# A change to a kernel

A Trainium2 kernel in Tile for eight cores. Each change is traced through the code before it is run; then its result is given, and at the end why.

## The inputs

From the reference program:

~~~python
kernel_name = 'mk_adj_resnorm_d4_adj_r2_82d9f9'
~~~

The reference program's inputs, by name, type and shape, before any split over the cores:

~~~text
x: bfloat16 [4096, 64]
adj: bfloat16 [4096, 4096]
L0_gnn_weight: bfloat16 [64, 64]
L0_gnn_bias: bfloat16 [64]
L1_gnn_W1: bfloat16 [64, 64]
L1_gnn_wih1: bfloat16 [192, 64]
L1_gnn_whh1: bfloat16 [192, 64]
L1_gnn_bih1: bfloat16 [192]
L1_gnn_bhh1: bfloat16 [192]
L1_gnn_W2: bfloat16 [64, 64]
L1_gnn_wih2: bfloat16 [192, 64]
L1_gnn_whh2: bfloat16 [192, 64]
L1_gnn_bih2: bfloat16 [192]
L1_gnn_bhh2: bfloat16 [192]
L2_gnn_W: bfloat16 [64, 64]
L3_gnn_W: bfloat16 [64, 128]
~~~

## The kernel

This version passes the check below.

~~~python
import ml_dtypes
import numpy as np
import concourse.bass as bass
import concourse.tile as tile
from concourse import mybir
DT = mybir.dt
ALU = mybir.AluOpType
AF = mybir.ActivationFunctionType
AX = mybir.AxisListType
ET = mybir.EngineType
NB = 8
CUT = 100.0
EPS = 1e-5
def input_shard_spec():
    return {"adj": (("core_a", "core_b", "hbm"), None)}
def kernel(tc, ins, outs):
    nc = tc.nc
    bf, f32, i16 = DT.bfloat16, DT.float32, DT.int16
    x, adj = ins["x"], ins["adj"]
    out = outs[0]
    pe = nc.tensor
    eye = np.eye(128, dtype=np.float32)
    tri = np.zeros((128, 128), dtype=np.float32)
    for p in range(128):
        tri[p, :p] = -128.0
    cen = np.kron(np.eye(2), np.eye(64) - 1.0 / 64.0).astype(np.float32)
    sel = np.zeros((128, 512), dtype=np.float32)
    for row, slot in ((0, 0), (1, 1), (2, 2), (3, 0), (4, 1), (5, 3)):
        sel[row, 128 * slot : 128 * slot + 128] = 1.0
    consts_np = np.concatenate(
        [eye, tri, np.full((128, 128), -128.0, np.float32), -128.0 * eye, cen, sel], axis=1
    ).astype(ml_dtypes.bfloat16)
    consts_d = nc.inline_tensor(consts_np, name="consts_np")
    with (
        tc.sbuf_pool(name="big", bufs=1) as big,
        tc.sbuf_pool(name="l0", bufs=5) as l0,
        tc.sbuf_pool(name="l0g", bufs=8) as l0g,
        tc.sbuf_pool(name="lw", bufs=2) as lw,
        tc.psum_pool(name="ps", bufs=1) as psp,
    ):
        banks = [psp.tile([128, 512], f32, name=f"bank{i}") for i in range(8)]
        consts = big.tile([128, 1152], bf, name="consts")
        ident = consts[:, 0:128]
        triw = consts[:, 128:256]
        onesw = consts[:, 256:384]
        m128 = consts[:, 384:512]
        cenw = consts[:, 512:640]
        selw = consts[:, 640:1152]
        nc.scalar.preload_act_table(AF.Abs_reciprocal_sqrt)
        xall = big.tile([128, NB, 256], bf, name="xall")
        adjr = [big.tile([128, 4, 512], bf, name=f"adjr{a}") for a in range(NB)]
        adjv = adj[:, :].rearrange("(p q) c -> p q c", q=4)
        sync_order = tc.manual_schedule(engines={ET.SP})
        sync_order.__enter__()
        nc.sync.dma_start(out=consts[:, 0:512], in_=consts_d[:, 0:512])
        def load_adj(a):
            nc.sync.dma_start(out=adjr[a][:], in_=adjv[:, :, 512 * a : 512 * a + 512])
        load_adj(7)
        load_adj(6)
        nc.sync.dma_start(out=consts[:, 512:1152], in_=consts_d[:, 512:1152])
        nc.sync.dma_start(out=xall[:], in_=x[:, :].rearrange("(a p t) f -> p a (t f)", a=NB, p=128))
        load_adj(5)
        xown = big.tile([128, 4, 64], bf, name="xown")
        pid = nc.gpsimd.partition_id()
        nc.gpsimd.dma_start(
            out=xown[:], in_=x[bass.ds(pid * 512, 512), :].rearrange("(p t) f -> p t f", t=4)
        )
        zt = big.tile([128, 512], bf, name="zt")
        nc.vector.memset(zt[:], 0.0)
        ones64 = big.tile([128, 64], bf, name="ones64")
        nc.vector.memset(ones64[:], 1.0)
        epst = big.tile([128, 1], f32, name="epst")
        nc.vector.memset(epst[:], EPS)
        gath = [[big.tile([128, NB, 128], bf, name=f"gath{k}{c}") for c in range(2)] for k in range(5)]
        adjT = [big.tile([128, 4, 512], bf, name=f"adjT{a}") for a in range(NB)]
        def bd_load(name, n, src):
            t = big.tile([128, n, 128], bf, name=name)
            nc.gpsimd.memset(t[:], 0.0)
            for h in range(2):
                s = slice(64 * h, 64 * h + 64)
                nc.sync.dma_start(out=t[s, :, s], in_=src)
            return t
        one = lambda w: w[:, :].unsqueeze(1)
        w0 = bd_load("w0", 1, one(ins["L0_gnn_weight"]))
        w2 = bd_load("w2", 1, one(ins["L2_gnn_W"]))
        load_adj(4)
        w3 = bd_load("w3", 2, ins["L3_gnn_W"][:, :].rearrange("o (s f) -> o s f", s=2))
        b0 = big.tile([128, 1], f32, name="b0")
        b0r = big.tile([128, 1], bf, name="b0r")
        for h in range(2):
            nc.sync.dma_start(
                out=b0r[64 * h : 64 * h + 64, :], in_=ins["L0_gnn_bias"][:].rearrange("(f o) -> f o", o=1)
            )
        nc.gpsimd.tensor_copy(b0[:], b0r[:])
        load_adj(3)
        gru_in = []
        for k in (1, 2):
            wih = bd_load(f"wih{k}", 3, ins[f"L1_gnn_wih{k}"][:, :].rearrange("(g o) f -> o g f", g=3))
            whh = bd_load(f"whh{k}", 3, ins[f"L1_gnn_whh{k}"][:, :].rearrange("(g o) f -> o g f", g=3))
            load_adj(4 - 2 * k)
            wd = bd_load(f"W{k}", 1, one(ins[f"L1_gnn_W{k}"]))
            bt = big.tile([128, 2, 64], bf, name=f"bt{k}")
            nc.gpsimd.memset(bt[:], 0.0)
            for i, nm in ((0, "bih"), (3, "bhh")):
                for h in range(2):
                    nc.sync.dma_start(
                        out=bt[i : i + 3, h, :], in_=ins[f"L1_gnn_{nm}{k}"][:].rearrange("(g f) -> g f", g=3)
                    )
            if k == 1:
                load_adj(1)
            gru_in.append((wd, wih, whh, bt))
        sync_order.__exit__(None, None, None)
        def bview(i, n):
            return banks[i][:].bitcast(bf)[:, 0:n]
        def mm(o, lhsT, rhs, start, stop):
            pe.matmul(o, lhsT=lhsT, rhs=rhs, start=start, stop=stop, skip_group_check=True)
        w02T = big.tile([128, 256], bf, name="w02T")
        w02c = big.tile([128, 256], bf, name="w02c")
        w0c, w2c = w02c[:, 0:128], w02c[:, 128:256]
        w3c = big.tile([128, 2, 128], bf, name="w3c")
        gru = []
        prep = []
        def prep_a():
            ps = bview(7, 256)
            pe.transpose(ps[:, 0:128], w0[:, 0, :], ident)
            pe.transpose(ps[:, 128:256], w2[:, 0, :], ident)
            nc.vector.tensor_copy(w02T[:], ps)
        def prep_b():
            ps = banks[7][:, 0:256]
            mm(ps[:, 0:128], w02T[:, 0:128], cenw, True, True)
            mm(ps[:, 128:256], w02T[:, 128:256], cenw, True, True)
            nc.vector.tensor_copy(w02c[:], ps)
        def prep_c():
            ps = banks[7][:, 0:256]
            mm(ps[:, 0:128], w3[:, 0, :], cenw, True, True)
            mm(ps[:, 128:256], w3[:, 1, :], cenw, True, True)
            nc.vector.tensor_tensor(w3c[:, 0, :], ps[:, 0:128], cenw, op=ALU.add)
            nc.vector.tensor_copy(w3c[:, 1, :], ps[:, 128:256])
        prep += [prep_a, prep_b, prep_c]
        for k in range(2):
            wd, wih, whh, bt = gru_in[k]
            wihT = big.tile([128, 384], bf, name=f"wihT{k}")
            wh = big.tile([128, 3, 128], bf, name=f"wh{k}")
            WT = big.tile([128, 128], bf, name=f"WT{k}")
            wi = big.tile([128, 3, 128], bf, name=f"wi{k}")
            gru.append((wi, wh, bt))
            def p1(wih=wih, wihT=wihT):
                ps = bview(7, 384)
                for g in range(3):
                    pe.transpose(ps[:, 128 * g : 128 * g + 128], wih[:, g, :], ident)
                nc.vector.tensor_copy(wihT[:], ps)
            def p2(whh=whh, wh=wh):
                ps = bview(7, 384)
                for g in range(3):
                    pe.transpose(ps[:, 128 * g : 128 * g + 128], whh[:, g, :], ident)
                nc.scalar.copy(wh[:].rearrange("p g o -> p (g o)"), ps)
            def p3(wd=wd, WT=WT):
                ps = bview(7, 128)
                pe.transpose(ps, wd[:, 0, :], ident)
                nc.vector.tensor_copy(WT[:], ps)
            def p4(WT=WT, wihT=wihT, wi=wi):
                ps = banks[7][:, 0:384]
                mm(ps, WT[:], wihT[:], True, True)
                nc.scalar.copy(wi[:].rearrange("p g o -> p (g o)"), ps)
            prep += [p1, p2, p3, p4]
        vl0 = l0.tile([128, 512], bf, name="vl")
        nc.gpsimd.memset(vl0[:], 0.0)
        nc.gpsimd.memset(vl0[0:1, :], -CUT)
        vl = {0: vl0}
        M, S2, V, W, G = {}, {}, {}, {}, {}
        agg0 = banks[5][:, 0:256]
        def tr(k, t):
            a = NB - 1 - k
            i = (2 * k + t // 2) % 3
            if t == 0:
                M[k] = l0.tile([128, 4, 512], bf, name="m")
                S2[k] = l0.tile([128, 2, 512], bf, name="s2")
                V[k] = l0.tile([128, 512], bf, name="v")
                W[k] = l0.tile([128, 4, 512], i16, name="w")
            pt = bview(i, 1024).rearrange("p (t n) -> p t n", t=2)
            for q in range(4):
                o = 256 * (q % 2) + 128 * (q // 2)
                pe.transpose(pt[:, t % 2, o : o + 128], adjr[a][:, q, t::4], ident)
            if t % 2 == 1:
                dst = adjT[a][:, t - 1 : t + 1, :]
                if t == 3 and k % 2 == 0:
                    nc.vector.tensor_copy(dst, pt)
                else:
                    nc.scalar.copy(dst, pt)
        def mask(k, tp):
            a = NB - 1 - k
            m = M[k]
            nc.vector.tensor_scalar(
                m[:, 2 * tp : 2 * tp + 2, :], adjT[a][:, 2 * tp : 2 * tp + 2, :], 0.0, None, op0=ALU.not_equal
            )
            nc.vector.tensor_tensor(S2[k][:, tp, :], m[:, 2 * tp, :], m[:, 2 * tp + 1, :], op=ALU.add)
            if tp == 1:
                eng = nc.vector if k in (0, NB - 1) else nc.gpsimd
                eng.tensor_tensor(V[k][:], S2[k][:, 0, :], S2[k][:, 1, :], op=ALU.add)
                if k < NB - 1:
                    vl[k + 1] = l0.tile([128, 512], bf, name="vl")
                    nc.gpsimd.tensor_tensor(vl[k + 1][:], vl[k][:], V[k][:], op=ALU.add)
        def chain(k, t, bank, base):
            ch = banks[bank][:]
            if base:
                mm(ch, onesw, vl[k][:], True, False)
                mm(ch, triw, V[k][:], False, True)
                if t == 1:
                    mm(ch, m128, S2[k][:, 1, :], False, True)
            else:
                mm(ch, m128, M[k][:, t + 1, :], False, True)
            if t != 0:
                G[k, t] = l0g.tile([128, 512], i16, name="g")
                nc.scalar.activation(G[k, t][:], ch, AF.Relu)
        def gate(k, t, bank):
            if t != 0:
                nc.vector.tensor_tensor(
                    W[k][:, t, :].bitcast(bf), G[k, t][:].bitcast(bf), M[k][:, t, :], op=ALU.mult
                )
            else:
                nc.vector.scalar_tensor_tensor(
                    W[k][:, t, :], banks[bank][:], 0.0, M[k][:, t, :], op0=ALU.max, op1=ALU.mult
                )
        def agg(k):
            a = NB - 1 - k
            for t in reversed(range(4)):
                for h in range(2):
                    mm(
                        agg0[64 * h : 64 * h + 64, :], xall[:, a, 64 * t : 64 * t + 64],
                        W[k][:, t, 256 * h : 256 * h + 256].bitcast(bf),
                        k == 0 and t == 3, k == NB - 1 and t == 0,
                    )
        CH = (3, 4, 6)
        order = {ET.PE, ET.Activation, ET.DVE}
        with tc.manual_schedule(engines=order):
            for _ in range(5):
                mm(banks[7][:], zt[:, 0:128], zt[:], True, True)
            for t in range(4):
                tr(0, t)
            mask(0, 0)
            mask(0, 1)
            for t in range(4):
                tr(1, t)
            mask(1, 0)
            steps = {}
            for k in range(6):
                for i in range(4):
                    steps[4 * k + 3 * i] = [(k, 3 - i, CH[k % 3], i == 0)]
            b6, b7 = (3, 1), (4, 2)
            for u, st in (
                (24, [(6, 3, b6[0], True)]),
                (25, [(6, 1, b6[1], True)]),
                (27, [(6, 2, b6[0], False)]),
                (28, [(6, 0, b6[1], False), (7, 3, b7[0], True)]),
                (29, [(7, 1, b7[1], True)]),
                (30, [(7, 2, b7[0], False)]),
                (31, [(7, 0, b7[1], False)]),
            ):
                steps[u] = steps.get(u, []) + st
            late = {u: [] for u in range(40)}
            for u, st in steps.items():
                for k, t, bank, base in st:
                    late[u + (1 if t == 0 or u >= 24 else 2)].append((k, t, bank))
            aggs = {4 * k + 12: k for k in range(5)} | {31: 5, 32: 6, 33: 7}
            for u in range(34):
                for st in steps.get(u, []):
                    chain(*st)
                for st in late[u]:
                    gate(*st)
                if u in aggs:
                    agg(aggs[u])
                kk, t = u // 4 + 2, u % 4
                if kk < NB:
                    tr(kk, t)
                if t == 0 and kk - 1 < NB:
                    mask(kk - 1, 1)
                if t == 3 and kk < NB:
                    mask(kk, 0)
                if u >= 19 and prep:
                    prep.pop(0)()
        PN, TF, GT, AG = (4, 6), (4, 6), (2, 3), (0, 1)
        DPS = 7
        cs = [slice(0, 128), slice(128, 256)]
        with (
            tc.collective(
                replica_groups=[list(range(8))], shared_outs=[g[:] for gg in gath for g in gg], sems=10
            ) as cc,
            tc.manual_schedule(engines={ET.PE}),
        ):
            pairs = [(a, t) for a in range(NB) for t in range(4)]
            left = list(pairs)
            def fill(n):
                for _ in range(n):
                    if left:
                        a, t = left.pop(0)
                        for h in range(2):
                            mm(
                                banks[DPS][64 * h : 64 * h + 64, 0:256], ones64[:],
                                adjT[a][:, t, 256 * h : 256 * h + 256], (a, t) == (0, 0), not left,
                            )
                    else:
                        mm(banks[5][:, 0:256], zt[:, 0:128], zt[:, 0:256], True, True)
            def pn(c):
                return banks[PN[c]][:, 0:128]
            def tf(c, i=0):
                return banks[TF[c]][:].bitcast(bf)[:, 512 + 128 * i : 640 + 128 * i]
            def gt(c, i):
                return banks[GT[c]][:, 128 * i : 128 * i + 128]
            def ag(c):
                return banks[AG[c]][:, 0:128]
            def to_feat(node, c, dst, i=0, eng=None):
                pe.transpose(tf(c, i), node, ident)
                nc.scalar.copy(dst, tf(c, i))
            def layer_norm(c, outs_):
                ss = lw.tile([128, 2], f32, name=f"ss{c}")
                for h in range(2):
                    sq = lw.tile([128, 64], bf, name=f"sq{c}{h}")
                    v = pn(c)[:, 64 * h : 64 * h + 64]
                    nc.scalar.activation(sq[:], v, AF.Square, accum_out=ss[:, h : h + 1])
                rs = lw.tile([128, 2], f32, name=f"rs{c}")
                nc.scalar.activation(rs[:], ss[:], AF.Abs_reciprocal_sqrt, bias=epst[:], scale=1.0 / 64.0)
                pv = pn(c).rearrange("p (h f) -> p h f", h=2)
                for o, ex in outs_:
                    sc = rs
                    if ex is not None:
                        sc = lw.tile([128, 2], f32, name=f"rse{c}")
                        nc.vector.tensor_tensor(sc[:], rs[:], ex, op=ALU.mult)
                    nc.vector.tensor_tensor(
                        o.rearrange("p (h f) -> p h f", h=2), pv,
                        sc[:].unsqueeze(2).to_broadcast([128, 2, 64]), op=ALU.mult,
                    )
            def send(k, c, payload):
                cc.remote_dma_broadcast_einops(
                    gath[k][c][:], payload, remote_sem=cc.sems[2 * k + c], repeat="R p f -> S p R f"
                )
            def recv(k):
                for c in range(2):
                    cc.wait_inc(cc.sems[2 * k + c], 16, acquire=[gath[k][c][:]])
            def spmm(k, p, c, start, stop, part=range(NB)):
                for a in part:
                    for t in range(2):
                        for h in range(2):
                            mm(
                                ag(c)[64 * h : 64 * h + 64, :], gath[k][p][:, a, 64 * t : 64 * t + 64],
                                adjT[a][:, 2 * p + t, 256 * h + 128 * c : 256 * h + 128 * c + 128],
                                start and (a, t) == (0, 0), stop and (a, t) == (NB - 1, 1),
                            )
            def node(name):
                return big.tile([128, 2, 128], bf, name=name)
            def feat(name):
                return big.tile([128, 256], bf, name=name)
            xoT = feat("xoT")
            xown2 = xown[:].rearrange("p (c h) f -> p c (h f)", c=2)
            for c in range(2):
                pe.transpose(tf(c), xown2[:, c, :], ident)
                nc.vector.tensor_scalar(xoT[:, cs[c]], tf(c), b0[:], None, op0=ALU.add)
            agg0s = feat("agg0s")
            for c in range(2):
                (nc.scalar.mul if c else nc.vector.tensor_scalar_mul)(
                    agg0s[:, cs[c]], agg0[:, cs[c]], float(2.0 ** (127 - CUT))
                )
            x1, x1T = node("x1"), feat("x1T")
            for c in range(2):
                mm(pn(c), xoT[:, cs[c]], cenw, True, False)
                mm(pn(c), agg0s[:, cs[c]], w0c, False, True)
            for c in range(2):
                layer_norm(c, [(x1[:, c, :], None)])
                send(0, c, x1[:, c, :])
            recv(0)
            fill(6)
            for c in range(2):
                to_feat(x1[:, c, :], c, x1T[:, cs[c]])
            def gru_pre(k, c, hT):
                wi, wh, bt = gru[k]
                mm(banks[GT[c]][:], bt[:].rearrange("o h f -> o (h f)"), selw, True, False)
                for i in (0, 1, 3):
                    mm(gt(c, i), wh[:, min(i, 2), :], hT[:, cs[c]], False, i == 3)
            def evac(c):
                ags = lw.tile([128, 128], bf, name=f"ags{c}")
                nc.vector.tensor_copy(ags[:], ag(c))
                return ags
            def gru_post(k, c, hT, ags):
                wi, wh, bt = gru[k]
                for i in (0, 2, 1):
                    mm(gt(c, i), wi[:, i, :], ags[:], False, True)
                r = lw.tile([128, 128], f32, name=f"r{c}")
                nc.scalar.activation(r[:], gt(c, 0), AF.Sigmoid)
                z = lw.tile([128, 128], bf, name=f"z{c}")
                nc.scalar.activation(z[:], gt(c, 1), AF.Sigmoid)
                omz = lw.tile([128, 128], bf, name=f"omz{c}")
                nc.scalar.activation(omz[:], gt(c, 1), AF.Sigmoid, scale=-1.0)
                t1 = lw.tile([128, 128], f32, name=f"t1{c}")
                nc.vector.tensor_tensor(t1[:], r[:], gt(c, 3), op=ALU.mult)
                t2 = lw.tile([128, 128], f32, name=f"t2{c}")
                nc.vector.tensor_tensor(t2[:], t1[:], gt(c, 2), op=ALU.add)
                zx = lw.tile([128, 128], bf, name=f"zx{c}")
                nc.vector.tensor_tensor(zx[:], z[:], hT[:, cs[c]], op=ALU.mult)
                n = lw.tile([128, 128], bf, name=f"n{c}")
                nc.scalar.activation(n[:], t2[:], AF.Tanh)
                t3 = lw.tile([128, 128], bf, name=f"t3{c}")
                nc.vector.tensor_tensor(t3[:], omz[:], n[:], op=ALU.mult)
                return t3, zx
            for c in range(2):
                gru_pre(0, c, x1T)
            fill(4)
            for c in range(2):
                spmm(0, 0, c, True, False)
            spmm(0, 1, 0, False, True)
            ags = evac(0)
            spmm(0, 1, 1, False, False, range(0, 5))
            tz = [gru_post(0, 0, x1T, ags)]
            spmm(0, 1, 1, False, True, range(5, NB))
            tz.append(gru_post(0, 1, x1T, evac(1)))
            fill(4)
            h1, h1T = node("h1"), feat("h1T")
            for c in range(2):
                t3, zx = tz[c]
                mm(pn(c), zx[:], ident, True, False)
                mm(pn(c), t3[:], ident, False, True)
                nc.vector.tensor_scalar(h1[:, c, :], pn(c), 0.0, None, op0=ALU.max)
                send(1, c, h1[:, c, :])
                fill(4)
            recv(1)
            for c in range(2):
                to_feat(h1[:, c, :], c, h1T[:, cs[c]])
            for c in range(2):
                gru_pre(1, c, h1T)
            fill(len(left))
            deg = big.tile([128, 256], f32, name="deg")
            rdeg = big.tile([128, 256], f32, name="rdeg")
            dcl = big.tile([128, 256], f32, name="dcl")
            dsq = big.tile([128, 256], f32, name="dsq")
            dinv = big.tile([128, 256], f32, name="dinv")
            dinvb = big.tile([128, 256], bf, name="dinvb")
            nc.vector.tensor_scalar(deg[:], banks[DPS][:, 0:256], 1.0, None, op0=ALU.add)
            for c in range(2):
                nc.vector.reciprocal(rdeg[:, cs[c]], deg[:, cs[c]])
            nc.vector.tensor_scalar(dcl[:], deg[:], 1e-35, None, op0=ALU.max)
            nc.scalar.activation(dsq[:], dcl[:], AF.Abs_reciprocal_sqrt)
            nc.vector.scalar_tensor_tensor(dinv[:], deg[:], 0.0, dsq[:], op0=ALU.is_gt, op1=ALU.mult)
            nc.vector.tensor_copy(dinvb[:], dinv[:])
            dnode = big.tile([128, 2, 2], f32, name="dnode")
            for c in range(2):
                spmm(1, 0, c, True, False)
            spmm(1, 1, 0, False, True)
            for c in range(2):
                pe.transpose(tf(c, 1), dinvb[:, cs[c]], ident)
                nc.vector.tensor_copy(dnode[:, c, :], tf(c, 1).rearrange("p (h f) -> p h f", h=2)[:, :, 0])
            ags = evac(0)
            spmm(1, 1, 1, False, False, range(0, 5))
            tz = [gru_post(1, 0, h1T, ags)]
            spmm(1, 1, 1, False, True, range(5, NB))
            tz.append(gru_post(1, 1, h1T, evac(1)))
            x2, y2, x2T, y2T = node("x2"), node("y2"), feat("x2T"), feat("y2T")
            for c in range(2):
                mm(pn(c), x1T[:, cs[c]], cenw, True, False)
            fill(4)
            for c in range(2):
                t3, zx = tz[c]
                hp = lw.tile([128, 128], bf, name=f"hp{c}")
                nc.vector.tensor_tensor(hp[:], t3[:], zx[:], op=ALU.add)
                hr = lw.tile([128, 128], bf, name=f"hr{c}")
                nc.vector.tensor_scalar(hr[:], hp[:], 0.0, None, op0=ALU.max)
                mm(pn(c), hr[:], cenw, False, True)
                fill(2)
            for c in range(2):
                layer_norm(c, [(y2[:, c, :], dnode[:, c, :]), (x2[:, c, :], None)])
                send(2, c, y2[:, c, :])
            recv(2)
            fill(4)
            for c in range(2):
                to_feat(y2[:, c, :], c, y2T[:, cs[c]])
                to_feat(x2[:, c, :], c, x2T[:, cs[c]], i=1)
            fill(6)
            def tail(k, scale, w):
                for c in range(2):
                    spmm(k, 0, c, k != 2, False)
                a = [lw.tile([128, 128], bf, name=f"ags{c}") for c in range(2)]
                spmm(k, 1, 0, False, True)
                nc.vector.tensor_tensor(a[0][:], ag(0), scale[:, cs[0]], op=ALU.mult)
                spmm(k, 1, 1, False, False, range(0, 5))
                mm(pn(0), a[0][:], w, False, True)
                spmm(k, 1, 1, False, True, range(5, NB))
                nc.vector.tensor_tensor(a[1][:], ag(1), scale[:, cs[1]], op=ALU.mult)
                fill(2)
                mm(pn(1), a[1][:], w, False, True)
                fill(6)
            for c in range(2):
                mm(ag(c), ident, y2T[:, cs[c]], True, False)
                mm(pn(c), x2T[:, cs[c]], cenw, True, False)
            tail(2, dinv, w2c)
            x3, x3T = node("x3"), feat("x3T")
            for c in range(2):
                layer_norm(c, [(x3[:, c, :], None)])
                send(3, c, x3[:, c, :])
            recv(3)
            for c in range(2):
                to_feat(x3[:, c, :], c, x3T[:, cs[c]])
            for c in range(2):
                mm(pn(c), x3T[:, cs[c]], w3c[:, 0, :], True, False)
            fill(8)
            tail(3, rdeg, w3c[:, 1, :])
            x4 = node("x4")
            for c in range(2):
                layer_norm(c, [(x4[:, c, :], None)])
                send(4, c, x4[:, c, :])
            recv(4)
            outv = out[:, :].rearrange("(a p c h) f -> c p a (h f)", a=NB, p=128, c=2)
            for c in range(2):
                (nc.scalar if c else nc.sync).dma_start(out=outv[c], in_=gath[4][c][:])
~~~

## The check

Each version is built for the chip and then run in the instruction-level simulator with its race detector on. The run must end, and the outputs must be finite and agree with the reference within bounds. A version can fail by a data race, a semaphore race, a deadlock, NaN or inf, wrong values, a read of memory that it has not written, or a refusal by the build. The simulator fills memory that was never written with NaN and refuses most reads of bytes that still belong to an earlier tile. Tile gives a tile its slot at its first write; tiles of one tag take their slots in the order in which the code first writes them, while other ready work may be reordered; a deadlock over slots is found when the kernel is built.

## Change 1, to the kernel above

~~~diff
--- before.py
+++ after.py
@@ -33,8 +33,8 @@
     consts_d = nc.inline_tensor(consts_np, name="consts_np")
     with (
         tc.sbuf_pool(name="big", bufs=1) as big,
-        tc.sbuf_pool(name="l0", bufs=5) as l0,
-        tc.sbuf_pool(name="l0g", bufs=8) as l0g,
+        tc.sbuf_pool(name="l0", bufs=4) as l0,
+        tc.sbuf_pool(name="l0m", bufs=5) as l0m,
         tc.sbuf_pool(name="lw", bufs=2) as lw,
         tc.psum_pool(name="ps", bufs=1) as psp,
     ):
@@ -52,12 +52,15 @@
         adjv = adj[:, :].rearrange("(p q) c -> p q c", q=4)
         sync_order = tc.manual_schedule(engines={ET.SP})
         sync_order.__enter__()
-        nc.sync.dma_start(out=consts[:, 0:512], in_=consts_d[:, 0:512])
+        nc.sync.dma_start(out=consts[:, 0:128], in_=consts_d[:, 0:128])
         def load_adj(a):
             nc.sync.dma_start(out=adjr[a][:], in_=adjv[:, :, 512 * a : 512 * a + 512])
-        load_adj(7)
+        for i in range(2):
+            nc.sync.dma_start(
+                out=adjr[7][:, 2 * i : 2 * i + 2, :], in_=adjv[:, 2 * i : 2 * i + 2, 3584:4096]
+            )
+        nc.sync.dma_start(out=consts[:, 128:1152], in_=consts_d[:, 128:1152])
         load_adj(6)
-        nc.sync.dma_start(out=consts[:, 512:1152], in_=consts_d[:, 512:1152])
         nc.sync.dma_start(out=xall[:], in_=x[:, :].rearrange("(a p t) f -> p a (t f)", a=NB, p=128))
         load_adj(5)
         xown = big.tile([128, 4, 64], bf, name="xown")
@@ -71,7 +74,9 @@
         nc.vector.memset(ones64[:], 1.0)
         epst = big.tile([128, 1], f32, name="epst")
         nc.vector.memset(epst[:], EPS)
-        gath = [[big.tile([128, NB, 128], bf, name=f"gath{k}{c}") for c in range(2)] for k in range(5)]
+        gath = [[big.tile([128, NB, 128], bf, name=f"gath{k}{c}")[:] for c in range(2)] for k in range(4)]
+        gout = big.tile([128, NB, 256], bf, name="gout")
+        gath.append([gout[:, :, 128 * c : 128 * c + 128] for c in range(2)])
         adjT = [big.tile([128, 4, 512], bf, name=f"adjT{a}") for a in range(NB)]
         def bd_load(name, n, src):
             t = big.tile([128, n, 128], bf, name=name)
@@ -131,7 +136,7 @@
             mm(ps[:, 128:256], w02T[:, 128:256], cenw, True, True)
             nc.vector.tensor_copy(w02c[:], ps)
         def prep_c():
-            ps = banks[7][:, 0:256]
+            ps = banks[5][:, 0:256]
             mm(ps[:, 0:128], w3[:, 0, :], cenw, True, True)
             mm(ps[:, 128:256], w3[:, 1, :], cenw, True, True)
             nc.vector.tensor_tensor(w3c[:, 0, :], ps[:, 0:128], cenw, op=ALU.add)
@@ -145,21 +150,21 @@
             wi = big.tile([128, 3, 128], bf, name=f"wi{k}")
             gru.append((wi, wh, bt))
             def p1(wih=wih, wihT=wihT):
-                ps = bview(7, 384)
+                ps = bview(5, 384)
                 for g in range(3):
                     pe.transpose(ps[:, 128 * g : 128 * g + 128], wih[:, g, :], ident)
                 nc.vector.tensor_copy(wihT[:], ps)
             def p2(whh=whh, wh=wh):
-                ps = bview(7, 384)
+                ps = bview(5, 384)
                 for g in range(3):
                     pe.transpose(ps[:, 128 * g : 128 * g + 128], whh[:, g, :], ident)
                 nc.scalar.copy(wh[:].rearrange("p g o -> p (g o)"), ps)
             def p3(wd=wd, WT=WT):
-                ps = bview(7, 128)
+                ps = bview(5, 128)
                 pe.transpose(ps, wd[:, 0, :], ident)
                 nc.vector.tensor_copy(WT[:], ps)
             def p4(WT=WT, wihT=wihT, wi=wi):
-                ps = banks[7][:, 0:384]
+                ps = banks[5][:, 0:384]
                 mm(ps, WT[:], wihT[:], True, True)
                 nc.scalar.copy(wi[:].rearrange("p g o -> p (g o)"), ps)
             prep += [p1, p2, p3, p4]
@@ -168,38 +173,40 @@
         nc.gpsimd.memset(vl0[0:1, :], -CUT)
         vl = {0: vl0}
         M, S2, V, W, G = {}, {}, {}, {}, {}
+        pts = {}
         agg0 = banks[5][:, 0:256]
         def tr(k, t):
             a = NB - 1 - k
             i = (2 * k + t // 2) % 3
             if t == 0:
-                M[k] = l0.tile([128, 4, 512], bf, name="m")
+                M[k] = l0m.tile([128, 4, 512], bf, name="m")
                 S2[k] = l0.tile([128, 2, 512], bf, name="s2")
                 V[k] = l0.tile([128, 512], bf, name="v")
                 W[k] = l0.tile([128, 4, 512], i16, name="w")
+                G[k] = l0.tile([128, 4, 512], i16, name="g")
             pt = bview(i, 1024).rearrange("p (t n) -> p t n", t=2)
             for q in range(4):
                 o = 256 * (q % 2) + 128 * (q // 2)
                 pe.transpose(pt[:, t % 2, o : o + 128], adjr[a][:, q, t::4], ident)
             if t % 2 == 1:
                 dst = adjT[a][:, t - 1 : t + 1, :]
-                if t == 3 and k % 2 == 0:
+                if k == 0:
+                    nc.vector.tensor_scalar(M[k][:, t - 1 : t + 1, :], pt, 0.0, None, op0=ALU.not_equal)
+                    nc.scalar.copy(dst, pt)
+                elif t == 3:
                     nc.vector.tensor_copy(dst, pt)
                 else:
                     nc.scalar.copy(dst, pt)
-        def mask(k, tp):
-            a = NB - 1 - k
+        def mask(k):
+            nc.vector.tensor_scalar(M[k][:], adjT[NB - 1 - k][:], 0.0, None, op0=ALU.not_equal)
+        def sums(k):
             m = M[k]
-            nc.vector.tensor_scalar(
-                m[:, 2 * tp : 2 * tp + 2, :], adjT[a][:, 2 * tp : 2 * tp + 2, :], 0.0, None, op0=ALU.not_equal
-            )
-            nc.vector.tensor_tensor(S2[k][:, tp, :], m[:, 2 * tp, :], m[:, 2 * tp + 1, :], op=ALU.add)
-            if tp == 1:
-                eng = nc.vector if k in (0, NB - 1) else nc.gpsimd
-                eng.tensor_tensor(V[k][:], S2[k][:, 0, :], S2[k][:, 1, :], op=ALU.add)
-                if k < NB - 1:
-                    vl[k + 1] = l0.tile([128, 512], bf, name="vl")
-                    nc.gpsimd.tensor_tensor(vl[k + 1][:], vl[k][:], V[k][:], op=ALU.add)
+            nc.vector.tensor_tensor(S2[k][:], m[:, 0::2, :], m[:, 1::2, :], op=ALU.add)
+            eng = nc.vector if k in (0, NB - 1) else nc.gpsimd
+            eng.tensor_tensor(V[k][:], S2[k][:, 0, :], S2[k][:, 1, :], op=ALU.add)
+            if k < NB - 1:
+                vl[k + 1] = l0.tile([128, 512], bf, name="vl")
+                nc.gpsimd.tensor_tensor(vl[k + 1][:], vl[k][:], V[k][:], op=ALU.add)
         def chain(k, t, bank, base):
             ch = banks[bank][:]
             if base:
@@ -209,18 +216,12 @@
                     mm(ch, m128, S2[k][:, 1, :], False, True)
             else:
                 mm(ch, m128, M[k][:, t + 1, :], False, True)
-            if t != 0:
-                G[k, t] = l0g.tile([128, 512], i16, name="g")
-                nc.scalar.activation(G[k, t][:], ch, AF.Relu)
-        def gate(k, t, bank):
-            if t != 0:
-                nc.vector.tensor_tensor(
-                    W[k][:, t, :].bitcast(bf), G[k, t][:].bitcast(bf), M[k][:, t, :], op=ALU.mult
-                )
-            else:
-                nc.vector.scalar_tensor_tensor(
-                    W[k][:, t, :], banks[bank][:], 0.0, M[k][:, t, :], op0=ALU.max, op1=ALU.mult
-                )
+            nc.scalar.activation(G[k][:, t, :], ch, AF.Relu)
+        def gate(k, p):
+            sl = slice(2 * p, 2 * p + 2)
+            nc.vector.tensor_tensor(
+                W[k][:, sl, :].bitcast(bf), G[k][:, sl, :].bitcast(bf), M[k][:, sl, :], op=ALU.mult
+            )
         def agg(k):
             a = NB - 1 - k
             for t in reversed(range(4)):
@@ -233,57 +234,65 @@
         CH = (3, 4, 6)
         order = {ET.PE, ET.Activation, ET.DVE}
         with tc.manual_schedule(engines=order):
-            for _ in range(5):
+            for _ in range(7):
                 mm(banks[7][:], zt[:, 0:128], zt[:], True, True)
             for t in range(4):
                 tr(0, t)
-            mask(0, 0)
-            mask(0, 1)
+            sums(0)
             for t in range(4):
                 tr(1, t)
-            mask(1, 0)
-            steps = {}
+            steps = {u: [] for u in range(36)}
+            gates = {u: [] for u in range(36)}
             for k in range(6):
                 for i in range(4):
-                    steps[4 * k + 3 * i] = [(k, 3 - i, CH[k % 3], i == 0)]
-            b6, b7 = (3, 1), (4, 2)
+                    steps[4 * k + 1 + 3 * i].append((k, 3 - i, CH[k % 3], i == 0))
+                gates[4 * k + 9].append((k, 1))
+                gates[4 * k + 12].append((k, 0))
             for u, st in (
-                (24, [(6, 3, b6[0], True)]),
-                (25, [(6, 1, b6[1], True)]),
-                (27, [(6, 2, b6[0], False)]),
-                (28, [(6, 0, b6[1], False), (7, 3, b7[0], True)]),
-                (29, [(7, 1, b7[1], True)]),
-                (30, [(7, 2, b7[0], False)]),
-                (31, [(7, 0, b7[1], False)]),
+                (25, (6, 3, 3, True)),
+                (27, (6, 2, 3, False)),
+                (29, (7, 3, 4, True)),
+                (29, (6, 1, 3, False)),
+                (30, (7, 1, 2, True)),
+                (31, (6, 0, 3, False)),
+                (32, (7, 2, 4, False)),
+                (33, (7, 0, 2, False)),
             ):
-                steps[u] = steps.get(u, []) + st
-            late = {u: [] for u in range(40)}
-            for u, st in steps.items():
-                for k, t, bank, base in st:
-                    late[u + (1 if t == 0 or u >= 24 else 2)].append((k, t, bank))
-            aggs = {4 * k + 12: k for k in range(5)} | {31: 5, 32: 6, 33: 7}
-            for u in range(34):
-                for st in steps.get(u, []):
+                steps[u].append(st)
+            gates[28].append((6, 1))
+            gates[32].append((6, 0))
+            gates[33].append((7, 1))
+            gates[34].append((7, 0))
+            aggs = {4 * k + 14: k for k in range(5)} | {33: 5, 34: 6, 35: 7}
+            for u in range(36):
+                kk, t = u // 4 + 2, u % 4
+                for st in steps[u]:
                     chain(*st)
-                for st in late[u]:
-                    gate(*st)
                 if u in aggs:
                     agg(aggs[u])
-                kk, t = u // 4 + 2, u % 4
                 if kk < NB:
                     tr(kk, t)
-                if t == 0 and kk - 1 < NB:
-                    mask(kk - 1, 1)
-                if t == 3 and kk < NB:
-                    mask(kk, 0)
-                if u >= 19 and prep:
+                mk = kk - 1
+                if t == 0 and mk == 7:
+                    mask(mk)
+                if t in (0, 1):
+                    for g in gates[u]:
+                        gate(*g)
+                if t == 0 and mk < 7:
+                    mask(mk)
+                if t == 1 and mk < NB:
+                    sums(mk)
+                if t in (2, 3):
+                    for g in gates[u]:
+                        gate(*g)
+                if u >= 26 and u % 2 == 0 and len(prep) > 9:
                     prep.pop(0)()
         PN, TF, GT, AG = (4, 6), (4, 6), (2, 3), (0, 1)
         DPS = 7
         cs = [slice(0, 128), slice(128, 256)]
         with (
             tc.collective(
-                replica_groups=[list(range(8))], shared_outs=[g[:] for gg in gath for g in gg], sems=10
+                replica_groups=[list(range(8))], shared_outs=[g for gg in gath[:4] for g in gg] + [gout[:]], sems=10
             ) as cc,
             tc.manual_schedule(engines={ET.PE}),
         ):
@@ -331,11 +340,11 @@
                     )
             def send(k, c, payload):
                 cc.remote_dma_broadcast_einops(
-                    gath[k][c][:], payload, remote_sem=cc.sems[2 * k + c], repeat="R p f -> S p R f"
+                    gath[k][c], payload, remote_sem=cc.sems[2 * k + c], repeat="R p f -> S p R f"
                 )
             def recv(k):
                 for c in range(2):
-                    cc.wait_inc(cc.sems[2 * k + c], 16, acquire=[gath[k][c][:]])
+                    cc.wait_inc(cc.sems[2 * k + c], 16, acquire=[gath[k][c]])
             def spmm(k, p, c, start, stop, part=range(NB)):
                 for a in part:
                     for t in range(2):
@@ -370,6 +379,10 @@
             fill(6)
             for c in range(2):
                 to_feat(x1[:, c, :], c, x1T[:, cs[c]])
+            prep_c, p1, p2, p3, p4, r1, r2, r3, r4 = prep
+            p2()
+            p1()
+            p3()
             def gru_pre(k, c, hT):
                 wi, wh, bt = gru[k]
                 mm(banks[GT[c]][:], bt[:].rearrange("o h f -> o (h f)"), selw, True, False)
@@ -402,7 +415,8 @@
                 return t3, zx
             for c in range(2):
                 gru_pre(0, c, x1T)
-            fill(4)
+            p4()
+            fill(2)
             for c in range(2):
                 spmm(0, 0, c, True, False)
             spmm(0, 1, 0, False, True)
@@ -411,7 +425,9 @@
             tz = [gru_post(0, 0, x1T, ags)]
             spmm(0, 1, 1, False, True, range(5, NB))
             tz.append(gru_post(0, 1, x1T, evac(1)))
-            fill(4)
+            r1()
+            r2()
+            fill(3)
             h1, h1T = node("h1"), feat("h1T")
             for c in range(2):
                 t3, zx = tz[c]
@@ -419,8 +435,11 @@
                 mm(pn(c), t3[:], ident, False, True)
                 nc.vector.tensor_scalar(h1[:, c, :], pn(c), 0.0, None, op0=ALU.max)
                 send(1, c, h1[:, c, :])
-                fill(4)
+                fill(3)
             recv(1)
+            r3()
+            r4()
+            prep_c()
             for c in range(2):
                 to_feat(h1[:, c, :], c, h1T[:, cs[c]])
             for c in range(2):
@@ -505,6 +524,4 @@
                 layer_norm(c, [(x4[:, c, :], None)])
                 send(4, c, x4[:, c, :])
             recv(4)
-            outv = out[:, :].rearrange("(a p c h) f -> c p a (h f)", a=NB, p=128, c=2)
-            for c in range(2):
-                (nc.scalar if c else nc.sync).dma_start(out=outv[c], in_=gath[4][c][:])
+            nc.sync.dma_start(out=out[:, :].rearrange("(a p t) f -> p a (t f)", a=NB, p=128), in_=gout[:])
~~~

### Trace

1. Hunks in order.
- Pools: `l0` goes to 4 bufs, `l0g` is dropped, `l0m` is new with 5 bufs.
- SP loads: `consts` splits at column 128 and `adjr[7]` splits in two.
- `gath`: four levels of APs, plus one `gout` tile for level 4.
- `prep_c`, `p1`–`p4`: bank 7 becomes bank 5.
- `tr`, `mask`, `sums`, `chain`, `gate`: `M[0]` is made from PSUM, masks cover whole blocks, every chain step goes through `G[k]`, and gates cover pairs.
- Step tables: new, with 36 trips; only two preps stay in the loop.
- Collective: `shared_outs` changes, nine preps run later, fill counts change, and there is one output DMA.

2. Space. `l0` and `l0g` held (1024+4096+2048+1024+4096)·5 + 1024·8 = 69632 bytes. The new pools hold (vl 1024 + s2 2048 + v 1024 + w 4096 + g 4096)·4 + 4096·5 = 69632. `gath` was 10·2048 = 20480; it is now 8·2048 + 4096 = 20480. There is no growth.

3. Loads. Columns 0:128 and 128:1152 cover `consts`; `triw` through `selw` lie in the second part. `3584:4096` equals 512·7 to 512·8, and i = 0, 1 cover q = 0..3. Every byte has a writer.

4. `tr(0, t)`. `tensor_scalar(M[k][:, t-1:t+1, :], pt, ...)` reads bf16 PSUM on VectorE and writes SBUF, which is legal. ScalarE's copy reads the same bank. Is that a bank conflict, reads against reads? The banks are tiles, and same-bank pairs of two engines in one tensor are serialized by the tracker. The block order of `pt` is the one that `adjT` gets, so the mask matches.

5. Mask timing. `tr(k,3)` runs at u = 4k-5, `mask(k)` at 4k-4, `sums(k)` at 4k-3, and `chain(k,3)` at 4k+1. For k=1 these are the preamble, 0, 1, 5. For k=4: 11, 12, 13, 17. For k=7: u=23, 24 (through `mk == 7`), 25, 29. `chain(0,3)` at u=1 follows `sums(0)`. The strided `m[:, 0::2, :] + m[:, 1::2, :]` has shape [128,2,512] and gives M0+M1 and M2+M3, as before.

6. Chains. For k<6, t = 3,2,1,0 fall at 4k+1, +4, +7, +10. Bank `CH[k % 3]` is reused at 4k+13, after its last activation. Block 6 uses bank 3 at 25, 27, 29, 31; k=3 left it at 22. Block 7 uses bank 4 at 29 and 32; k=4 left it at 26. It uses bank 2 at 30 and 33; `tr(7,1)` used bank 2 at u=21. Is the sum right now that (6,1) is not a base? It adds M[2] to a bank already holding base and M[3], which equals the `m128·S2[1]` form. Block 7 keeps base t=1 with S2[1], then adds M[1] for t=0.

7. Gates. `gate(k,1)` at 4k+9 needs chains at 4k+1 and 4k+4; `gate(k,0)` at 4k+12 needs 4k+7 and 4k+10. For k=6: 28 after 27, and 32 after 31. For k=7: 33 after 32, and 34 after 33. No gate is skipped, since t in (0,1) or (2,3) covers every u. Aggregations: k=0 at 14 after 12; k=4 at 30 after 28; 5 at 33 after 32; 6 at 34 after 32; 7 at 35 after 34. In each trip `agg` precedes `gate`, yet every needed gate is in an earlier trip.

8. Values of t=0. ScalarE Relu writes int16 and the product is taken as bf16 with 0 or 1. The sums are multiples of 128 up to 12800, so the bit pattern is a normal power of two or zero and the product is exact. This matches the removed max-and-multiply form.

9. Slots. `M[k+5]` is first written at 4k+16, and `M[k]` is last read at 4k+12. `G[k+4]`: 4k+17 against 4k+12. `W[k+4]`: 4k+25 against agg at 4k+14. `S2` and `V` at k+4: 4k+13 against `sums(k)` at 4k-3 for `S2` and the chain read at 4k+1 for `V`. `vl[k+4]`: 4k+9 against 4k+1. `M[0]` is written by `tr`, `M[1]` at u=0. Can an ordered engine stand before the instruction that frees its slot? Each release belongs to an earlier trip, so no cycle forms.

10. Bank 5. `agg0` accumulates there from u=14 to 35. Could a prep clear its has_written bits? There are 11 preps; `len(prep) > 9` pops only `prep_a` at 26 and `prep_b` at 28, both on bank 7. The other nine unpack into nine names and run after `agg0s` has read `agg0`. The write-after-read is a tracked tile dependency.

11. Prep consumers. `p2` comes before `gru_pre(0)`; `p1`, `p3`, `p4` come before `gru_post(0)`. `r2` comes before `gru_pre(1)`, `r1`, `r3`, `r4` before `gru_post(1)`, and `prep_c` before the `w3c` matmul. The default arguments bind each k's tiles.

12. Degree sum in bank 7. No prep touches it once `fill` starts. Pairs used: 6+2+3+3+3 = 17; `fill(len(left))` takes the other 15, for a total of 32. Later fills go to bank 5, where `prep_c`'s matmuls and reads come first in the code and are tracked.

13. `gout`. `gath[4][c]` is columns 128c:128c+128 of each 256. Senders c=0 and c=1 write disjoint bytes and keep semaphores 8 and 9. `recv(4)` waits 16 on each and acquires both slices, together all of `gout`, before the single SP DMA. Column 128c + 64h + f is row t = 2c+h, so `(a p t) f -> p a (t f)` is the same output map. Is `gout[:]` in `shared_outs` enough for sends to its slices? It holds those bytes; how the builder matches slices is not printed.

14. Levels 0–3 now store `[:]` APs; `gath[k][p][:, a, ...]` indexes them with the same bytes.

15. Weighing. No step found a fault. The riskiest new access is the interleaved remote write into `gout`; it is closed by `acquire=[gath[k][c]]` on both halves before the output DMA. The move to bank 5 is closed by `len(prep) > 9`. The forecast is a pass, with some doubt over the handling of slices of one shared tile.

Verdict before the run: it passes the check (chance of passing: 83 in 100).

### Result

The version passed the check.

## Why change 1 passed

A near version deadlocked:

~~~text
concourse.bass_interp.DeadlockException: Deadlock detected!
Tile m_495 (needed by I-542, InstTensorScalarPtr from kernel.py::200) is waiting for a slot of tag 'm' (without tag= or offset=, a tile's tag is its name) of pool 'l0' (bufs=4); all of that tag's slots are held by m_328, m_363, m_401, m_448.
If the tiles on a line above must be live at the same time, raise bufs= for their tag or give some of them another tag.
Core 0, ins I-543, InstTensorTensor from kernel.py::221 deadlocked waiting for instruction I-542, InstTensorScalarPtr from kernel.py::200 to start in instruction I-543
[cut]
~~~

From that version to this one:

~~~diff
--- before.py
+++ after.py
@@ -35,4 +35,5 @@
         tc.sbuf_pool(name="big", bufs=1) as big,
         tc.sbuf_pool(name="l0", bufs=4) as l0,
+        tc.sbuf_pool(name="l0m", bufs=5) as l0m,
         tc.sbuf_pool(name="lw", bufs=2) as lw,
         tc.psum_pool(name="ps", bufs=1) as psp,
@@ -179,5 +180,5 @@
             i = (2 * k + t // 2) % 3
             if t == 0:
-                M[k] = l0.tile([128, 4, 512], bf, name="m")
+                M[k] = l0m.tile([128, 4, 512], bf, name="m")
                 S2[k] = l0.tile([128, 2, 512], bf, name="s2")
                 V[k] = l0.tile([128, 512], bf, name="v")
@@ -263,5 +264,5 @@
             gates[33].append((7, 1))
             gates[34].append((7, 0))
-            aggs = {4 * k + 14: k for k in range(5)} | {32: 5, 33: 6, 35: 7}
+            aggs = {4 * k + 14: k for k in range(5)} | {33: 5, 34: 6, 35: 7}
             for u in range(36):
                 kk, t = u // 4 + 2, u % 4
~~~

The version holds because `M` keeps five slots (`l0m`, `bufs=5`) while the other block tiles drop to four. The tight spot is u=24 on VectorE, whose order is fixed by `tc.manual_schedule(engines=order)`. There `if t == 0 and mk == 7` puts `mask(7)`, the first write of `M[7]`, ahead of `gate(3, 0)`, which falls at 4·3+12 = 24. With five slots `M[7]` takes that of `M[2]`, last read by `gate(2, 0)` at u=20.

With `l0` at four slots, `M[7]` needs the slot of `M[3]`, whose last reader is that later gate. The near message fits: the `TensorScalarPtr` I-542 wants a slot of tag `m`, all four are held, and the `TensorTensor` I-543 waits for I-542 to start. The message names no block; likely I-542 is `mask(7)`, I-543 is `gate(3, 0)`, and the holders are `M[3]` to `M[6]`. For `M[4]` to `M[6]` four slots would do, since `if t == 0 and mk < 7` puts the mask after the gate of the same trip.

The other changed line, `aggs`, has no part in this deadlock, which concerns slots of tag `m`. It removes a second fault that the message does not report: the near version ran `agg(5)` at u=32, before `gate(5, 0)` in the same trip had written `W[5][:, 0:2, :]`. Step 7 checks the repaired order, with `agg(5)` at 33.

The rule comes from the message and Tile's slot rule: a tile takes its slot at its first write, so in a fixed engine order that write must not precede the last use of the tile whose slot it needs.

The trace in hindsight. The forecast was right. Step 9 decided it: `M[k+5]` at 4k+16 against `M[k]` at 4k+12 gives 24 against 20 for `M[7]`. It did not note that `mask(7)` precedes `gate(3, 0)`, the reason four slots would fail.

Step 9 is false in "`W[k+4]`: 4k+25" for two blocks: `W[6]` is first written at u=28 and `W[7]` at u=33, not 33 and 37. The conclusion stands, as `agg(2)` is at 22 and `agg(3)` at 26.

Step 15 ranked `gout` as riskiest; the pass settles step 13's doubt about slices of one shared tile for the check, not for the chip.

To carry over. When slots are cut for a tile used under a fixed engine order, compare each first write with the last read of the tile whose slot it takes, including the order inside one trip and any special case such as `mk == 7`.
